# A change to a kernel

A Trainium2 kernel in raw Bass. Each change is traced through the code before it is run; then its result is given, and at the end why.

## The inputs

The reference program's inputs, by name, type and shape:

~~~text
x: float32 [8, 128, 512]
itok_B_0_23: int32 [8]
L0_cond_W: float32 [512, 512]
L0_cond_b: float32 [512]
L0_cond_lora_As: float32 [32, 512, 16]
L0_cond_lora_Bs: float32 [32, 16, 512]
L0_ffn_base_w: float32 [512, 512]
L0_ffn_base_b: float32 [512]
L0_ffn_A: float32 [64, 512]
L0_ffn_B: float32 [16, 512, 64]
L0_ffn_router_w: float32 [16, 512]
~~~

## The kernel

This version passes the check below.

~~~python
from contextlib import ExitStack
import concourse.bass as bass
from concourse import mybir
F32 = mybir.dt.float32
F32R = mybir.dt.float32r
I32 = mybir.dt.int32
ALU = mybir.AluOpType
ACT = mybir.ActivationFunctionType
AX_X = mybir.AxisListType.X
P = 128
NT = 8
D = 512
KC = D // P
R = 16
RH = 64
E = 16
SMALL = RH + E
W2N = D + SMALL
MVN = R + W2N
MVA = MVN + R
W2H = W2N // 2
MVH = MVN // 2
BANK = 512
GN = E * RH
GC = GN // P
GH = GC // 2
SLOTS = 32
AL = 2 * KC * R
LORA_SCALE = 2.0
DELTA_SCALE = 0.5
TOPW_EPS = 1e-6
HR = 4 * R
HT = HR + 2
NB = 3
FOLDS = (2, 1, 0, 3)
W_LEFT, W_RIGHT = slice(0, D // 2), slice(D // 2, D)
W2_LEFT, W2_RIGHT = slice(D, D + W2H), slice(D + W2H, D + W2N)
WARM_UP = 13
ACT_TABLES = 2
def adaln_ffn_kernel(nc, x_t, x_n, w_cat, tables, slots, b1, b2, experts, out):
    with ExitStack() as ctx:
        def sb(name, shape, dt=F32):
            return ctx.enter_context(nc.sbuf_tensor(name, shape, dt))
        def bank(name, shape=(P, D)):
            return ctx.enter_context(nc.psum_tensor(name, list(shape), F32))
        def sem(name):
            return ctx.enter_context(nc.semaphore(name))
        xt_raw = sb("xt_raw", [P, NT, KC * P])
        xn = sb("xn", [P, NT, D])
        w_raw_all = sb("w_raw_all", [P, KC * (D + W2N)])
        w_raw = w_raw_all[:, :].rearrange("p (k n) -> p k n", k=KC)
        lora_raw = sb("lora_raw", [P, NT, AL])
        exp_raw_all = sb("exp_raw_all", [P, GC * D])
        exp_raw = exp_raw_all[:, :].rearrange("p (c n) -> p c n", c=GC)
        slot_row = sb("slot_row", [1, NT], I32)
        b1_col = sb("b1_col", [P, KC])
        b2_row = sb("b2_row", [1, D])
        w_hi_all = sb("w_hi_all", [P, KC * (D + W2N)], F32R)
        w_lo_all = sb("w_lo_all", [P, KC * (D + W2N)], F32R)
        w_hi = w_hi_all[:, :].rearrange("p (k n) -> p k n", k=KC)
        w_lo = w_lo_all[:, :].rearrange("p (k n) -> p k n", k=KC)
        lb_hi = sb("lb_hi", [P, KC, NT * R], F32R)
        lb_lo = sb("lb_lo", [P, KC, NT * R], F32R)
        p_hi = sb("p_hi", [P, KC, MVA], F32R)
        p_lo = sb("p_lo", [P, KC, MVA], F32R)
        c_hi = sb("c_hi", [P, W2N], F32R)
        c_lo = sb("c_lo", [P, W2N], F32R)
        bias_part = sb("bias_part", [P, W2N])
        bp_hi = sb("bp_hi", [P, W2N], F32R)
        bp_lo = sb("bp_lo", [P, W2N], F32R)
        bias_hi = sb("bias_hi", [1, W2N], F32R)
        bias_lo = sb("bias_lo", [1, W2N], F32R)
        c_stack = sb("c_stack", [HT, NT, W2N], F32R)
        e_hi = sb("e_hi", [P, GC, D], F32R)
        e_lo = sb("e_lo", [P, GC, D], F32R)
        x_hi = sb("x_hi", [P, 2, KC, P], F32R)
        x_lo = sb("x_lo", [P, 2, KC, P], F32R)
        ident = sb("ident", [P, P])
        ones = sb("ones", [P, P], F32R)
        zeros = e_hi[:, 0, 0:2 * P]
        h_stack = sb("h_stack", [P, HT])
        ht = sb("ht", [HT, 2, P], F32R)
        routed = sb("routed", [P, 2, SMALL])
        neg_max = sb("neg_max", [P, 1])
        probs = sb("probs", [P, E + 8])
        prob_sum = sb("prob_sum", [P, 1])
        top8 = sb("top8", [P, 8])
        den0 = sb("den0", [P, 1])
        den = sb("den", [P, 1])
        rden = sb("rden", [P, 1])
        weight_rows = w_raw_all[:, 0:NB * GC * P].rearrange("p (a j n) -> p a j n", a=NB, j=GC)
        hidden = w_raw_all[:, NB * GC * P:NB * (GC + 1) * P].rearrange("p (a n) -> p a n", a=NB)
        weight_cols = w_raw_all[RH:SMALL, NB * (GC + 1) * P:NB * (GC + 2) * P].rearrange(
            "p (a n) -> p a n", a=NB)
        g = exp_raw_all[:, 0:GC * P].rearrange("p (j n) -> p j n", j=GC)
        gt_hi = w_hi_all[:, 0:2 * GC * P].rearrange("p (a j n) -> p a j n", a=2, j=GC)
        gt_lo = w_lo_all[:, 0:2 * GC * P].rearrange("p (a j n) -> p a j n", a=2, j=GC)
        spill = nc.dram_tensor("spill", (NT, 2, GC, P), F32, kind="Internal").ap()
        c_spill = nc.dram_tensor("c_spill", (2, NT, R, W2N), F32, kind="Internal").ap()
        pairs = [bank(f"pair{n}", (P, 2 * BANK)) for n in range(4)]
        ps_c = pairs[1]
        ps_b = pairs[2]
        ps_z = pairs[0:2]
        ps_d = [pairs[2][:, 0:BANK], pairs[2][:, BANK:]]
        ps_warm = pairs[3][:, BANK:BANK + 2 * P]
        ps_ht = pairs[3][0:HT, 0:P]
        ps_rt = pairs[3][0:SMALL, P:2 * P]
        rest = pairs[3][:, BANK:BANK + E + 8]
        picked = pairs[3][:, BANK + 2 * E:BANK + 3 * E]
        ps_last = [ps_d[1][:, 0:D // 2], pairs[0][:, 0:D // 2]]
        def w2_cols(ps):
            return ps[:, BANK - W2H:BANK + W2H]
        a_cols = (slice(0, R), slice(MVN, MVA))
        z_lora = (BANK - MVH, BANK + MVH - R)
        z_small = (BANK - MVH + R, BANK - MVH)
        z_base = (z_small[0] + SMALL, z_small[1] + SMALL)
        first_half = ((slice(BANK - MVH, BANK), slice(0, MVH)),
                      (slice(BANK, BANK + MVH), slice(R + MVH, MVA)))
        other_half = ((slice(BANK, BANK + MVH), slice(MVH, MVN)),
                      (slice(BANK - MVH, BANK), slice(R, R + MVH)))
        in_w = [sem(f"in_w{k}") for k in range(KC)]
        in_w2_left = sem("in_w2_left")
        in_w_left = sem("in_w_left")
        in_w2_right = sem("in_w2_right")
        in_slots = sem("in_slots")
        in_lora = sem("in_lora")
        in_b = sem("in_b")
        in_xt = [sem("in_xt_first"), sem("in_xt_next"), sem("in_xt_rest")]
        in_exp = [sem(f"in_exp{q}") for q in range(4)]
        in_xn = [sem("in_xn_first"), sem("in_xn_rest")]
        stacked = [sem(f"stacked{t}") for t in range(NT)]
        stacked_bias = sem("stacked_bias")
        c_spilled = sem("c_spilled")
        spilled = [sem(f"spilled{n}") for n in range(NB)]
        doubled = [sem(f"doubled{n}") for n in range(NB)]
        spread = [sem(f"spread{n}") for n in range(NB)]
        stored = sem("stored")
        wh_first = sem("wh_first")
        wh_left = sem("wh_left")
        wh_done = sem("wh_done")
        wl_first = sem("wl_first")
        wl_done = sem("wl_done")
        lbh_done = sem("lbh_done")
        lbl_done = sem("lbl_done")
        pe_p = sem("pe_p")
        ph_done = sem("ph_done")
        pl_done = sem("pl_done")
        pe_c = sem("pe_c")
        ch_done = sem("ch_done")
        cl_done = sem("cl_done")
        bias_step = sem("bias_step")
        bph_done = sem("bph_done")
        bpl_done = sem("bpl_done")
        pe_bias = sem("pe_bias")
        bh_done = sem("bh_done")
        bl_done = sem("bl_done")
        eh_done = sem("eh_done")
        el_pool_done = sem("el_pool_done")
        el_done = sem("el_done")
        warm = sem("warm")
        pe_warm = sem("pe_warm")
        consts = sem("consts")
        xh_done = sem("xh_done")
        lah_done = sem("lah_done")
        xl_early = sem("xl_early")
        x_done = sem("x_done")
        pe_first = sem("pe_first")
        pe_x = sem("pe_x")
        hh_done = sem("hh_done")
        hl_done = sem("hl_done")
        pe_ht = sem("pe_ht")
        ht_done = sem("ht_done")
        pe_z = sem("pe_z")
        small_done = sem("small_done")
        max_done = sem("max_done")
        exp_done = sem("exp_done")
        top_done = sem("top_done")
        top_cut = sem("top_cut")
        rest_done = sem("rest_done")
        picked_done = sem("picked_done")
        den0_done = sem("den0_done")
        den_done = sem("den_done")
        rden_done = sem("rden_done")
        weights_done = sem("weights_done")
        pe_rt = sem("pe_rt")
        wc_done = sem("wc_done")
        rt_done = sem("rt_done")
        acc_done = sem("acc_done")
        g_done = sem("g_done")
        gh_done = sem("gh_done")
        gl_done = sem("gl_done")
        pe_d = sem("pe_d")
        out_done = sem("out_done")
        block = ctx.enter_context(nc.Block())
        @block.sync
        def _(sp):
            def load_w(k):
                sp.dma_start(w_raw[:, k, :], w_cat[k]).then_inc(in_w[k], 16)
            for cols, landed in ((W2_LEFT, in_w2_left), (W_LEFT, in_w_left), (W2_RIGHT, in_w2_right),
                                 (W_RIGHT, in_w[0])):
                sp.dma_start(w_raw[:, 0, cols], w_cat[0, :, cols]).then_inc(landed, 16)
            sp.dma_start(slot_row[:, :], slots).then_inc(in_slots, 16)
            for k in range(1, KC):
                load_w(k)
            sp.dma_start(xt_raw[:, 0:2, :], x_t[:, 0:2, :]).then_inc(in_xt[0], 16)
            sp.wait_ge(in_slots, 16)
            for t in range(NT - ACT_TABLES):
                slot = sp.value_load(slot_row[0:1, t:t + 1], min_val=0, max_val=SLOTS - 1)
                src = tables[bass.ds(slot, 1), :, :].rearrange("o p n -> p (o n)")
                sp.dma_start(lora_raw[:, t, :], src).then_inc(in_lora, 16)
            for n, (part, done) in enumerate(((bias_hi, bh_done), (bias_lo, bl_done))):
                sp.wait_ge(done, 1)
                sp.dma_start(c_stack[HR + n:HR + n + 1, :, :].bitcast(F32),
                             part[0:1, :].unsqueeze(1).to_broadcast([1, NT, W2N]).bitcast(F32)
                             ).then_inc(stacked_bias, 16)
            for part, done, rows in ((c_hi, ch_done, 0), (c_lo, cl_done, 2)):
                sp.wait_ge(done, 1)
                for n in range(rows, rows + 2):
                    sp.dma_start(c_stack[n * R:(n + 1) * R, 0, :].bitcast(F32),
                                 part[0:R, :].bitcast(F32)).then_inc(stacked[0], 16)
            def stack(t):
                for n in range(2):
                    sp.dma_start(c_stack[2 * n * R:2 * (n + 1) * R, t, :].bitcast(F32),
                                 c_spill[n, t].unsqueeze(0).to_broadcast([2, R, W2N])).then_inc(stacked[t], 16)
            sp.wait_ge(c_spilled, 32)
            for t in range(1, 4):
                stack(t)
            def spread_routing(t):
                b = t % NB
                sp.wait_ge(wc_done, t + 1)
                sp.dma_start(spill[t].rearrange("a j n -> (a j) n"), weight_cols[:, b, :]).then_inc(spilled[b], 16)
                sp.wait_ge(rt_done, t + 1)
                sp.dma_start(hidden[RH:P, b, :], hidden[0:RH, b, :]).then_inc(doubled[b], 16)
                sp.wait_ge(spilled[b], 16 * (t // NB + 1))
                if t >= NB:
                    sp.wait_ge(g_done, 2 * (t - NB) + 2)
                for a in range(2):
                    sp.dma_start(weight_rows[a * RH:(a + 1) * RH, b, :, :],
                                 spill[t, a].partition_broadcast(RH)).then_inc(spread[b], 16)
            def store(t):
                sp.wait_ge(out_done, t + 1)
                sp.dma_start(out[t], xn[:, t, :]).then_inc(stored, 16)
            spread_routing(0)
            for t in range(1, NB):
                spread_routing(t)
                stack(2 * t + 2)
                stack(2 * t + 3)
            for t in range(NT - 1):
                if t >= 1:
                    store(t - 1)
                if t + NB < NT:
                    spread_routing(t + NB)
            store(NT - 2)
            for half in range(2):
                cols = slice(half * D // 2, (half + 1) * D // 2)
                sp.wait_ge(out_done, NT + half)
                sp.dma_start(out[NT - 1, :, cols], xn[:, NT - 1, cols]).then_inc(stored, 16)
            sp.wait_ge(stored, 16 * (NT + 1))
        @block.gpsimd
        def _(pool):
            pool.memset(ident[:, :], 0.0).then_inc(consts, 1)
            pool.wait_ge(consts, 1)
            pool.affine_select(out=ident[:, :], in_=ident[:, :], compare_op=ALU.not_equal, fill=1.0,
                               base=0, pattern=[[-1, P]], channel_multiplier=1).then_inc(consts, 1)
            pool.memset(ones[:, :].bitcast(F32), 1.0).then_inc(consts, 1)
            pool.memset(probs[:, E:E + 8], -1.0).then_inc(consts, 1)
            pool.memset(h_stack[:, HR:HT], 1.0).then_inc(consts, 1)
            def x_lo_part(t):
                par = t % 2
                pool.wait_ge(xh_done, t + 1)
                pool.tensor_tensor(x_lo[:, par].rearrange("p k n -> p (k n)"), xt_raw[:, t, :],
                                   x_hi[:, par].rearrange("p k n -> p (k n)").bitcast(F32),
                                   ALU.subtract).then_inc(x_done, 1)
            def lora_a_parts(t):
                cols = a_cols[t % 2]
                la = lora_raw[:, t, 0:KC * R].rearrange("p (k r) -> p k r", k=KC)
                pool.wait_ge(in_lora, 16 * NT)
                if t >= 2:
                    pool.wait_ge(pe_first, t - 1)
                pool.tensor_copy(p_hi[:, :, cols], la).then_inc(lah_done, 1)
                pool.wait_ge(lah_done, t + 1)
                pool.tensor_tensor(p_lo[:, :, cols], la, p_hi[:, :, cols].bitcast(F32),
                                   ALU.subtract).then_inc(x_done, 1)
            def split_experts_lo(q):
                js = slice(q * GC // 4, (q + 1) * GC // 4)
                pool.wait_ge(eh_done, q + 1)
                pool.tensor_tensor(e_lo[:, js, :], exp_raw[:, js, :], e_hi[:, js, :].bitcast(F32),
                                   ALU.subtract).then_inc(el_pool_done, 1)
            lora_a_parts(0)
            lora_a_parts(1)
            x_lo_part(2)
            lora_a_parts(2)
            split_experts_lo(2)
            x_lo_part(3)
            lora_a_parts(3)
            split_experts_lo(3)
            for t in range(4, NT):
                x_lo_part(t)
                lora_a_parts(t)
        @block.scalar
        def _(act):
            act.dma_start(b1_col[:, :], b1).then_inc(in_b, 16)
            act.dma_start(b2_row[:, :], b2).then_inc(in_b, 16)
            act.wait_ge(in_w_left, 16)
            nc.scalar.activation(w_hi[:, 0, W_LEFT], w_raw[:, 0, W_LEFT], ACT.Copy).then_inc(wh_left, 1)
            act.wait_ge(in_w[0], 16)
            nc.scalar.activation(w_hi[:, 0, W_RIGHT], w_raw[:, 0, W_RIGHT], ACT.Copy).then_inc(wh_done, 1)
            act.wait_ge(in_slots, 16)
            for t in range(NT - ACT_TABLES, NT):
                slot = act.value_load(slot_row[0:1, t:t + 1], min_val=0, max_val=SLOTS - 1)
                src = tables[bass.ds(slot, 1), :, :].rearrange("o p n -> p (o n)")
                act.dma_start(lora_raw[:, t, :], src).then_inc(in_lora, 16)
            for k in range(1, KC):
                act.wait_ge(in_w[k], 16)
                nc.scalar.activation(w_hi[:, k, :], w_raw[:, k, :], ACT.Copy).then_inc(wh_done, 1)
            def x_hi_part(t):
                par = t % 2
                if t >= 2:
                    act.wait_ge(pe_x, t - 1)
                nc.scalar.activation(x_hi[:, par].rearrange("p k n -> p (k n)"), xt_raw[:, t, :],
                                     ACT.Copy).then_inc(xh_done, 1)
            def split_experts(q):
                js = slice(q * GC // 4, (q + 1) * GC // 4)
                act.wait_ge(in_exp[q], 16)
                nc.scalar.activation(e_hi[:, js, :], exp_raw[:, js, :], ACT.Copy).then_inc(eh_done, 1)
            def folded_hi(n):
                act.wait_ge(pe_p, n + 1)
                nc.scalar.activation(p_hi[:, FOLDS[n], R:MVN], w2_cols(pairs[FOLDS[n]]),
                                     ACT.Copy).then_inc(ph_done, 1)
            def load_experts(q):
                js = slice(q * GC // 4, (q + 1) * GC // 4)
                act.dma_start(exp_raw[:, js, :], experts[:, js, :]).then_inc(in_exp[q], 16)
            act.wait_ge(in_xt[0], 16)
            x_hi_part(0)
            x_hi_part(1)
            load_experts(0)
            load_experts(1)
            act.dma_start(xt_raw[:, 2:4, :], x_t[:, 2:4, :]).then_inc(in_xt[1], 16)
            load_experts(2)
            act.dma_start(xn[:, 0:2, :], x_n[:, 0:2, :]).then_inc(in_xn[0], 16)
            load_experts(3)
            act.wait_ge(bias_step, KC + 1)
            nc.scalar.activation(bp_hi[:, :], bias_part[:, :], ACT.Copy).then_inc(bph_done, 1)
            folded_hi(0)
            act.wait_ge(in_lora, 16 * NT)
            nc.scalar.activation(lb_hi[:, :, :].rearrange("p k (t r) -> p t k r", t=NT),
                                 lora_raw[:, :, KC * R:AL].rearrange("p t (k r) -> p t k r", k=KC),
                                 ACT.Copy).then_inc(lbh_done, 1)
            for n in range(1, KC):
                folded_hi(n)
            act.wait_ge(pe_bias, 1)
            nc.scalar.activation(bias_hi[:, :], w2_cols(ps_b)[0:1, :], ACT.Copy).then_inc(bh_done, 1)
            act.wait_ge(pe_warm, 1)
            split_experts(0)
            split_experts(1)
            act.wait_ge(pe_c, 1)
            nc.scalar.activation(c_hi[:, :], w2_cols(ps_c), ACT.Copy).then_inc(ch_done, 1)
            for n, (part, done) in enumerate(((c_hi, ch_done), (c_lo, cl_done))):
                act.wait_ge(done, 1)
                act.dma_start(c_spill[n].rearrange("t r n -> (t r) n"),
                              part[:, :].bitcast(F32)).then_inc(c_spilled, 16)
            act.dma_start(xt_raw[:, 4:NT, :], x_t[:, 4:NT, :]).then_inc(in_xt[2], 16)
            act.dma_start(xn[:, 2:NT, :], x_n[:, 2:NT, :]).then_inc(in_xn[1], 16)
            h_parts = h_stack[:, 0:HR].rearrange("p (a b r) -> p a b r", a=2, b=2)
            def lora_hi(t):
                z = z_lora[t % 2]
                act.wait_ge(pe_first, t + 1)
                if t >= 1:
                    act.wait_ge(pe_ht, t)
                src = ps_z[t % 2][:, z:z + R].unsqueeze(1).to_broadcast([P, 2, R])
                nc.scalar.activation(h_parts[:, :, 0, :].bitcast(F32R), src, ACT.Copy, scale=LORA_SCALE).then_inc(hh_done, 1)
            def lora_t(t):
                act.wait_ge(pe_ht, t + 1)
                if t >= 2:
                    act.wait_ge(pe_z, t - 1)
                else:
                    act.wait_ge(consts, 5)
                nc.scalar.activation(ht[:, t % 2, :], ps_ht, ACT.Copy).then_inc(ht_done, 1)
            def exps(t):
                act.wait_ge(small_done, t + 1)
                act.wait_ge(max_done, t + 1)
                if t >= 1:
                    act.wait_ge(picked_done, t)
                    act.wait_ge(den0_done, t)
                else:
                    act.wait_ge(consts, 5)
                nc.scalar.activation(probs[:, 0:E], routed[:, t % 2, RH:SMALL], ACT.Exp,
                                     bias=neg_max[:, 0:1],
                                     accum_out=prob_sum[:, 0:1]).then_inc(exp_done, 1)
            def routing_rows(t):
                b = t % NB
                act.wait_ge(pe_rt, t + 1)
                if t >= NB:
                    act.wait_ge(spilled[b], 16 * (t // NB))
                    act.wait_ge(g_done, 2 * (t - NB) + 2)
                nc.scalar.activation(weight_cols[:, b, :], ps_rt[RH:SMALL, :], ACT.Copy).then_inc(wc_done, 1)
                nc.scalar.activation(hidden[0:RH, b, :], ps_rt[0:RH, :], ACT.Copy).then_inc(rt_done, 1)
            def g_hi(t, half):
                js = slice(half * GH, (half + 1) * GH)
                act.wait_ge(g_done, 2 * t + half + 1)
                if t >= 2:
                    act.wait_ge(pe_d, t - 1)
                nc.scalar.activation(gt_hi[:, t % 2, js, :], g[:, js, :], ACT.Copy).then_inc(gh_done, 1)
            lora_hi(0)
            split_experts(2)
            act.wait_ge(in_xt[1], 16)
            lora_t(0)
            x_hi_part(2)
            lora_hi(1)
            exps(0)
            lora_t(1)
            split_experts(3)
            x_hi_part(3)
            lora_hi(2)
            routing_rows(0)
            exps(1)
            act.wait_ge(in_xt[2], 16)
            lora_t(2)
            x_hi_part(4)
            lora_hi(3)
            routing_rows(1)
            exps(2)
            lora_t(3)
            g_hi(0, 0)
            g_hi(0, 1)
            lora_hi(4)
            routing_rows(2)
            exps(3)
            for t in range(NT - 1):
                if t + 5 < NT:
                    x_hi_part(t + 5)
                if t + 4 < NT:
                    lora_t(t + 4)
                g_hi(t + 1, 0)
                g_hi(t + 1, 1)
                if t + NB < NT:
                    routing_rows(t + NB)
                if t + 4 < NT:
                    exps(t + 4)
                if t + 5 < NT:
                    lora_hi(t + 5)
        @block.vector
        def _(dve):
            nc.vector.memset(zeros.bitcast(F32), 0.0).then_inc(warm, 1)
            dve.wait_ge(in_w2_left, 16)
            nc.vector.tensor_copy(w_hi[:, 0, W2_LEFT], w_raw[:, 0, W2_LEFT]).then_inc(wh_first, 1)
            dve.wait_ge(in_w2_right, 16)
            nc.vector.tensor_copy(w_hi[:, 0, W2_RIGHT], w_raw[:, 0, W2_RIGHT]).then_inc(wh_first, 1)
            dve.wait_ge(wh_first, 2)
            nc.vector.tensor_tensor(w_lo[:, 0, D:], w_raw[:, 0, D:], w_hi[:, 0, D:].bitcast(F32),
                                    ALU.subtract).then_inc(wl_first, 1)
            dve.wait_ge(wh_left, 1)
            dve.wait_ge(wh_done, 1)
            nc.vector.tensor_tensor(w_lo[:, 0, 0:D], w_raw[:, 0, 0:D], w_hi[:, 0, 0:D].bitcast(F32),
                                    ALU.subtract).then_inc(wl_done, 1)
            def bias_part_of(k):
                if k == 0:
                    dve.wait_ge(in_b, 32)
                    nc.vector.tensor_scalar(bias_part[:, :], w_raw[:, 0, D:], b1_col[:, 0:1], None,
                                            ALU.mult).then_inc(bias_step, 1)
                    dve.wait_ge(bias_step, 1)
                    nc.vector.tensor_tensor(bias_part[0:1, SMALL:], bias_part[0:1, SMALL:], b2_row[0:1, :],
                                            ALU.add).then_inc(bias_step, 1)
                else:
                    dve.wait_ge(bias_step, k + 1)
                    nc.vector.scalar_tensor_tensor(out=bias_part[:, :], in0=w_raw[:, k, D:],
                                                   scalar=b1_col[:, k:k + 1], in1=bias_part[:, :],
                                                   op0=ALU.mult, op1=ALU.add).then_inc(bias_step, 1)
            bias_part_of(0)
            for k in range(1, KC):
                dve.wait_ge(wh_done, k + 1)
                nc.vector.tensor_tensor(w_lo[:, k, :], w_raw[:, k, :], w_hi[:, k, :].bitcast(F32),
                                        ALU.subtract).then_inc(wl_done, 1)
            for k in range(1, KC):
                bias_part_of(k)
            def folded_lo(n):
                dve.wait_ge(ph_done, n + 1)
                m = FOLDS[n]
                nc.vector.tensor_tensor(p_lo[:, m, R:MVN], w2_cols(pairs[m]),
                                        p_hi[:, m, R:MVN].bitcast(F32), ALU.subtract).then_inc(pl_done, 1)
            def split_experts_lo(q):
                js = slice(q * GC // 4, (q + 1) * GC // 4)
                dve.wait_ge(eh_done, q + 1)
                nc.vector.tensor_tensor(e_lo[:, js, :], exp_raw[:, js, :], e_hi[:, js, :].bitcast(F32),
                                        ALU.subtract).then_inc(el_done, 1)
            for t in range(2):
                dve.wait_ge(xh_done, t + 1)
                nc.vector.tensor_tensor(x_lo[:, t].rearrange("p k n -> p (k n)"), xt_raw[:, t, :],
                                        x_hi[:, t].rearrange("p k n -> p (k n)").bitcast(F32),
                                        ALU.subtract).then_inc(xl_early, 1)
            dve.wait_ge(bph_done, 1)
            nc.vector.tensor_tensor(bp_lo[:, :], bias_part[:, :], bp_hi[:, :].bitcast(F32),
                                    ALU.subtract).then_inc(bpl_done, 1)
            folded_lo(0)
            dve.wait_ge(lbh_done, 1)
            nc.vector.tensor_tensor(lb_lo[:, :, :].rearrange("p k (t r) -> p t k r", t=NT),
                                    lora_raw[:, :, KC * R:AL].rearrange("p t (k r) -> p t k r", k=KC),
                                    lb_hi[:, :, :].rearrange("p k (t r) -> p t k r", t=NT).bitcast(F32),
                                    ALU.subtract).then_inc(lbl_done, 1)
            for n in range(1, KC):
                folded_lo(n)
            dve.wait_ge(bh_done, 1)
            nc.vector.tensor_tensor(bias_lo[:, :], w2_cols(ps_b)[0:1, :], bias_hi[:, :].bitcast(F32),
                                    ALU.subtract).then_inc(bl_done, 1)
            dve.wait_ge(ch_done, 1)
            nc.vector.tensor_tensor(c_lo[:, :], w2_cols(ps_c), c_hi[:, :].bitcast(F32),
                                    ALU.subtract).then_inc(cl_done, 1)
            h_parts = h_stack[:, 0:HR].rearrange("p (a b r) -> p a b r", a=2, b=2)
            def lora_lo(t):
                z = z_lora[t % 2]
                dve.wait_ge(hh_done, t + 1)
                nc.vector.scalar_tensor_tensor(
                    out=h_parts[:, :, 1, :].bitcast(F32R),
                    in0=ps_z[t % 2][:, z:z + R].unsqueeze(1).to_broadcast([P, 2, R]),
                    scalar=LORA_SCALE, in1=h_parts[:, :, 0, :],
                    op0=ALU.mult, op1=ALU.subtract).then_inc(hl_done, 1)
            def read_z(t):
                par = t % 2
                dve.wait_ge(pe_z, t + 1)
                if t >= 2:
                    dve.wait_ge(pe_rt, t - 1)
                if t >= 1:
                    dve.wait_ge(exp_done, t)
                nc.vector.tensor_copy(routed[:, par, :],
                                      ps_z[par][:, z_small[par]:z_base[par]]).then_inc(small_done, 1)
                dve.wait_ge(small_done, t + 1)
                nc.vector.tensor_reduce(neg_max[:, :], routed[:, par, RH:SMALL], AX_X, ALU.max,
                                        negate=True).then_inc(max_done, 1)
                dve.wait_ge(in_xn[0 if t < 2 else 1], 16)
                nc.vector.tensor_tensor(xn[:, t, :], ps_z[par][:, z_base[par]:z_base[par] + D], xn[:, t, :],
                                        ALU.add).then_inc(acc_done, 1)
            def route(t):
                dve.wait_ge(consts, 5)
                dve.wait_ge(exp_done, t + 1)
                nc.vector.max(top8[:, :], probs[:, :]).then_inc(top_done, 1)
                dve.wait_ge(top_done, t + 1)
                nc.vector.memset(top8[:, 2:8], -1.0).then_inc(top_cut, 1)
                nc.vector.tensor_scalar(den0[:, :], prob_sum[:, :], TOPW_EPS, top8[:, 0:1],
                                        ALU.mult, ALU.add).then_inc(den0_done, 1)
                dve.wait_ge(top_cut, t + 1)
                nc.vector.match_replace(rest, top8[:, :], probs[:, :], 0.0).then_inc(rest_done, 1)
                dve.wait_ge(den0_done, t + 1)
                nc.vector.tensor_scalar(den[:, :], den0[:, :], top8[:, 1:2], -1.0 / DELTA_SCALE,
                                        ALU.add, ALU.mult).then_inc(den_done, 1)
                dve.wait_ge(rest_done, t + 1)
                nc.vector.tensor_tensor(picked, rest[:, 0:E], probs[:, 0:E],
                                        ALU.subtract).then_inc(picked_done, 1)
                dve.wait_ge(den_done, t + 1)
                nc.vector.reciprocal(rden[:, :], den[:, :]).then_inc(rden_done, 1)
                dve.wait_ge(picked_done, t + 1)
                dve.wait_ge(rden_done, t + 1)
                nc.vector.tensor_scalar(routed[:, t % 2, RH:SMALL].rearrange("p (a j) -> p j a", a=2),
                                        picked.rearrange("p (j a) -> p j a", a=2), rden[:, 0:1],
                                        None, ALU.mult).then_inc(weights_done, 1)
            def weigh(t, half):
                b = t % NB
                js = slice(half * GH, (half + 1) * GH)
                if half == 0:
                    dve.wait_ge(doubled[b], 16 * (t // NB + 1))
                    dve.wait_ge(spread[b], 32 * (t // NB + 1))
                    if t == 0:
                        dve.wait_ge(el_done, 2)
                        dve.wait_ge(el_pool_done, 2)
                if t >= 1:
                    dve.wait_ge(gh_done, 2 * (t - 1) + half + 1)
                    dve.wait_ge(gl_done, 2 * (t - 1) + half + 1)
                nc.vector.tensor_tensor(g[:, js, :], weight_rows[:, b, js, :],
                                        hidden[:, b, :].unsqueeze(1).to_broadcast([P, GH, P]),
                                        ALU.mult).then_inc(g_done, 1)
            def g_lo(t, half):
                js = slice(half * GH, (half + 1) * GH)
                dve.wait_ge(gh_done, 2 * t + half + 1)
                nc.vector.tensor_tensor(gt_lo[:, t % 2, js, :], g[:, js, :],
                                        gt_hi[:, t % 2, js, :].bitcast(F32),
                                        ALU.subtract).then_inc(gl_done, 1)
            def finish(t):
                dve.wait_ge(pe_d, t + 1)
                dve.wait_ge(acc_done, t + 1)
                nc.vector.tensor_tensor(xn[:, t, :], ps_d[t % 2], xn[:, t, :], ALU.add).then_inc(out_done, 1)
            split_experts_lo(0)
            lora_lo(0)
            split_experts_lo(1)
            read_z(0)
            lora_lo(1)
            route(0)
            read_z(1)
            lora_lo(2)
            route(1)
            read_z(2)
            lora_lo(3)
            route(2)
            weigh(0, 0)
            weigh(0, 1)
            g_lo(0, 0)
            g_lo(0, 1)
            lora_lo(4)
            read_z(3)
            route(3)
            for t in range(NT - 1):
                if t >= 1:
                    finish(t - 1)
                weigh(t + 1, 0)
                weigh(t + 1, 1)
                g_lo(t + 1, 0)
                g_lo(t + 1, 1)
                if t + 4 < NT:
                    read_z(t + 4)
                    route(t + 4)
                if t + 5 < NT:
                    lora_lo(t + 5)
            finish(NT - 2)
            for half in range(2):
                cols = slice(half * D // 2, (half + 1) * D // 2)
                dve.wait_ge(pe_d, NT + half)
                dve.wait_ge(acc_done, NT)
                nc.vector.tensor_tensor(xn[:, NT - 1, cols], ps_last[half], xn[:, NT - 1, cols],
                                        ALU.add).then_inc(out_done, 1)
        @block.tensor
        def _(pe):
            def mm(out_ap, lhs, rhs, first, last):
                return nc.tensor.matmul(out_ap, lhs, rhs, start=first, stop=last)
            def halves(pair, lo_col, border, lhs, rhs, first, last):
                mm(pair[:, lo_col:BANK], lhs, rhs[:, 0:border], first, last)
                n = rhs.shape[-1] - border
                return mm(pair[:, BANK:BANK + n], lhs, rhs[:, border:], first, last)
            pe.wait_ge(warm, 1)
            for _ in range(WARM_UP):
                last = mm(ps_warm, zeros[:, 0:P], zeros, True, True)
            last.then_inc(pe_warm, 1)
            def fold_pass(m, k, lhs, rhs, first, last):
                return halves(pairs[m], BANK - W2H, W2H, lhs[:, k, m * P:(m + 1) * P],
                              rhs[:, k, D:], first, last)
            def fold_first(m, out_cols, cols):
                mm(pairs[m][:, out_cols], w_hi[:, 0, m * P:(m + 1) * P], w_hi[:, 0, cols], True, False)
            pe.wait_ge(wh_first, 1)
            pe.wait_ge(wh_left, 1)
            fold_first(0, slice(BANK - W2H, BANK), W2_LEFT)
            fold_first(1, slice(BANK - W2H, BANK), W2_LEFT)
            pe.wait_ge(wh_first, 2)
            fold_first(0, slice(BANK, BANK + W2H), W2_RIGHT)
            fold_first(1, slice(BANK, BANK + W2H), W2_RIGHT)
            pe.wait_ge(wh_done, 1)
            for m in range(KC // 2, KC):
                fold_pass(m, 0, w_hi, w_hi, True, False)
            pe.wait_ge(wl_first, 1)
            for m in range(KC):
                fold_pass(m, 0, w_hi, w_lo, False, False)
            pe.wait_ge(wl_done, 1)
            for m in range(KC):
                fold_pass(m, 0, w_lo, w_hi, False, False)
            for k in range(1, KC - 1):
                pe.wait_ge(wh_done, k + 1)
                for m in range(KC):
                    fold_pass(m, k, w_hi, w_hi, False, False)
                pe.wait_ge(wl_done, k + 1)
                for m in range(KC):
                    fold_pass(m, k, w_hi, w_lo, False, False)
                    fold_pass(m, k, w_lo, w_hi, False, False)
            def fold_last(m):
                fold_pass(m, KC - 1, w_hi, w_hi, False, False)
                fold_pass(m, KC - 1, w_hi, w_lo, False, False)
                fold_pass(m, KC - 1, w_lo, w_hi, False, True).then_inc(pe_p, 1)
            pe.wait_ge(wh_done, KC)
            pe.wait_ge(wl_done, KC)
            for m in FOLDS:
                fold_last(m)
            pe.wait_ge(consts, 5)
            pe.wait_ge(bph_done, 1)
            pe.wait_ge(bpl_done, 1)
            pe.wait_ge(pl_done, 1)
            halves(ps_b, BANK - W2H, W2H, ones[:, :], bp_hi[:, :], True, False)
            halves(ps_b, BANK - W2H, W2H, ones[:, :], bp_lo[:, :], False, True).then_inc(pe_bias, 1)
            pe.wait_ge(lbh_done, 1)
            pe.wait_ge(lbl_done, 1)
            pe.wait_ge(pl_done, 2)
            for k in range(KC):
                for n, (lhs, rhs) in enumerate(((lb_hi, w_hi), (lb_hi, w_lo), (lb_lo, w_hi))):
                    last = halves(ps_c, BANK - W2H, W2H, lhs[:, k, :], rhs[:, k, D:],
                                  k == 0 and n == 0, k == KC - 1 and n == 2)
            last.then_inc(pe_c, 1)
            def x_first(t):
                if t < 2:
                    pe.wait_ge(xl_early, t + 1)
                    pe.wait_ge(x_done, t + 1)
                else:
                    pe.wait_ge(x_done, 2 * t)
                if t >= 2:
                    pe.wait_ge(acc_done, t - 1)
                elif t == 1:
                    pe.wait_ge(cl_done, 1)
                out_cols, cols = first_half[t % 2]
                x_side(t, out_cols, cols).then_inc(pe_first, 1)
            def x_other(t):
                out_cols, cols = other_half[t % 2]
                x_side(t, out_cols, cols).then_inc(pe_x, 1)
            def x_side(t, out_cols, cols):
                par = t % 2
                for k in range(KC):
                    if t == 0 and k == 0:
                        pe.wait_ge(pl_done, KC)
                    for n, (lhs, rhs) in enumerate(((x_hi, p_hi), (x_hi, p_lo), (x_lo, p_hi))):
                        last = mm(ps_z[par][:, out_cols], lhs[:, par, k, :], rhs[:, k, cols],
                                  k == 0 and n == 0, k == KC - 1 and n == 2)
                return last
            def lora_transpose(t):
                pe.wait_ge(hh_done, t + 1)
                pe.wait_ge(hl_done, t + 1)
                if t == 0:
                    pe.wait_ge(pl_done, KC)
                else:
                    pe.wait_ge(ht_done, t)
                if t >= 2:
                    pe.wait_ge(rt_done, t - 1)
                nc.tensor.transpose(ps_ht, h_stack[:, :], ident[:, :]).then_inc(pe_ht, 1)
            def lora_product(t):
                par = t % 2
                pe.wait_ge(ht_done, t + 1)
                pe.wait_ge(stacked[t], 64 if t == 0 else 32)
                if t == 0:
                    pe.wait_ge(stacked_bias, 32)
                border = BANK - z_small[par]
                nc.tensor.matmul(ps_z[par][:, z_small[par]:BANK], ht[:, par, :], c_stack[:, t, 0:border],
                                 start=False, stop=True, skip_group_check=True)
                nc.tensor.matmul(ps_z[par][:, BANK:BANK + W2N - border], ht[:, par, :], c_stack[:, t, border:],
                                 start=False, stop=True, skip_group_check=True).then_inc(pe_z, 1)
            def routing_transpose(t):
                pe.wait_ge(weights_done, t + 1)
                if t >= 1:
                    pe.wait_ge(rt_done, t)
                pe.wait_ge(ht_done, min(t + 2, NT))
                nc.tensor.transpose(ps_rt, routed[:, t % 2, :], ident[:, :]).then_inc(pe_rt, 1)
            def experts_product(t, chunks, out_ap, cols):
                par = t % 2
                for c in chunks:
                    if c in (0, GH):
                        pe.wait_ge(gh_done, 2 * t + (1 if c == 0 else 2))
                        pe.wait_ge(gl_done, 2 * t + (1 if c == 0 else 2))
                    for n, (lhs, rhs) in enumerate(((gt_hi, e_hi), (gt_hi, e_lo), (gt_lo, e_hi))):
                        last = mm(out_ap, lhs[:, par, c, :], rhs[:, c, cols],
                                  c == 0 and n == 0, c == GC - 1 and n == 2)
                if chunks[-1] == GC - 1:
                    last.then_inc(pe_d, 1)
            def iteration(t):
                def experts_part(*chunks):
                    experts_product(t, chunks, ps_d[t % 2], slice(0, D))
                if t + 4 < NT:
                    x_other(t + 4)
                if t >= 2:
                    pe.wait_ge(out_done, t - 1)
                experts_part(0)
                if t + 4 < NT:
                    lora_transpose(t + 4)
                experts_part(1, 2, 3)
                if t + NB < NT:
                    routing_transpose(t + NB)
                experts_part(4, 5)
                if t + 4 < NT:
                    lora_product(t + 4)
                experts_part(6)
                if t + 5 < NT:
                    x_first(t + 5)
                experts_part(7)
            x_first(0)
            x_other(0)
            lora_transpose(0)
            x_first(1)
            lora_product(0)
            x_other(1)
            lora_transpose(1)
            x_first(2)
            lora_product(1)
            routing_transpose(0)
            x_other(2)
            lora_transpose(2)
            x_first(3)
            lora_product(2)
            routing_transpose(1)
            x_other(3)
            lora_transpose(3)
            x_first(4)
            lora_product(3)
            routing_transpose(2)
            pe.wait_ge(eh_done, 4)
            pe.wait_ge(el_done, 2)
            pe.wait_ge(el_pool_done, 2)
            pe.wait_ge(bl_done, 1)
            for t in range(NT - 1):
                iteration(t)
            pe.wait_ge(acc_done, NT - 1)
            pe.wait_ge(out_done, NT - 2)
            for half in range(2):
                experts_product(NT - 1, range(GC), ps_last[half], slice(half * D // 2, (half + 1) * D // 2))
def kernel(x, itok_B_0_23, L0_cond_W, L0_cond_b, L0_cond_lora_As, L0_cond_lora_Bs, L0_ffn_base_w,
           L0_ffn_base_b, L0_ffn_A, L0_ffn_B, L0_ffn_router_w):
    import numpy as np
    import concourse.bacc as bacc
    from concourse.bass_utils import run_bass_kernel_spmd
    c = np.ascontiguousarray
    x = np.asarray(x)
    x_t = c(x.reshape(NT, P, KC, P).transpose(3, 0, 2, 1).reshape(P, NT, KC * P))
    x_n = c(x.transpose(1, 0, 2))
    w2 = np.concatenate([np.asarray(L0_ffn_A).T, np.asarray(L0_ffn_router_w).T,
                         np.asarray(L0_ffn_base_w).T], axis=1)
    w_cat = c(np.concatenate([np.asarray(L0_cond_W), w2], axis=1).reshape(KC, P, D + W2N))
    a = np.asarray(L0_cond_lora_As).reshape(SLOTS, KC, P, R).transpose(0, 2, 1, 3).reshape(SLOTS, P, KC * R)
    b = np.asarray(L0_cond_lora_Bs).reshape(SLOTS, R, KC, P).transpose(0, 3, 2, 1).reshape(SLOTS, P, KC * R)
    tables = c(np.concatenate([a, b], axis=2))
    ex = np.asarray(L0_ffn_B).transpose(0, 2, 1).reshape(GC, P, D)
    arrays = {
        "x_t": x_t, "x_n": x_n, "w_cat": w_cat, "tables": tables,
        "slots": c(np.asarray(itok_B_0_23).reshape(1, NT)),
        "b1": c(np.asarray(L0_cond_b).reshape(KC, P).T), "b2": c(np.asarray(L0_ffn_base_b).reshape(1, D)),
        "experts": c(ex.transpose(1, 0, 2)),
    }
    nc = bacc.Bacc("TRN2", target_bir_lowering=False, num_devices=1)
    aps = [nc.dram_tensor(n, v.shape, mybir.dt.from_np(v.dtype), kind="ExternalInput").ap()
           for n, v in arrays.items()]
    out = nc.dram_tensor("out", (NT, P, D), F32, kind="ExternalOutput").ap()
    adaln_ffn_kernel(nc, *aps, out)
    r = run_bass_kernel_spmd(nc, [arrays], core_ids=[0])
    return r.results[0]["out"]
~~~

## The check

Each version is built for the chip and then run in the instruction-level simulator with its race detector on. The run must end, and the outputs must be finite and agree with the reference within bounds. A version can fail by a data race, a semaphore race, a deadlock, NaN or inf, wrong values, a read of memory that it has not written, or a refusal by the build. The simulator fills memory that was never written with NaN and refuses most reads of bytes that still belong to an earlier tile.

## Change 1, to the kernel above

~~~diff
--- before.py
+++ after.py
@@ -96,7 +96,7 @@
         gt_hi = w_hi_all[:, 0:2 * GC * P].rearrange("p (a j n) -> p a j n", a=2, j=GC)
         gt_lo = w_lo_all[:, 0:2 * GC * P].rearrange("p (a j n) -> p a j n", a=2, j=GC)
         spill = nc.dram_tensor("spill", (NT, 2, GC, P), F32, kind="Internal").ap()
-        c_spill = nc.dram_tensor("c_spill", (2, NT, R, W2N), F32, kind="Internal").ap()
+        c_spill = nc.dram_tensor("c_spill", (NT, R, 4, W2N), F32, kind="Internal").ap()
         pairs = [bank(f"pair{n}", (P, 2 * BANK)) for n in range(4)]
         ps_c = pairs[1]
         ps_b = pairs[2]
@@ -127,7 +127,7 @@
         in_b = sem("in_b")
         in_xt = [sem("in_xt_first"), sem("in_xt_next"), sem("in_xt_rest")]
         in_exp = [sem(f"in_exp{q}") for q in range(4)]
-        in_xn = [sem("in_xn_first"), sem("in_xn_rest")]
+        in_xn = [sem("in_xn_first"), sem("in_xn_next"), sem("in_xn_rest")]
         stacked = [sem(f"stacked{t}") for t in range(NT)]
         stacked_bias = sem("stacked_bias")
         c_spilled = sem("c_spilled")
@@ -202,6 +202,8 @@
             sp.dma_start(slot_row[:, :], slots).then_inc(in_slots, 16)
             for k in range(1, KC):
                 load_w(k)
+            sp.dma_start(b1_col[:, :], b1).then_inc(in_b, 16)
+            sp.dma_start(b2_row[:, :], b2).then_inc(in_b, 16)
             sp.dma_start(xt_raw[:, 0:2, :], x_t[:, 0:2, :]).then_inc(in_xt[0], 16)
             sp.wait_ge(in_slots, 16)
             for t in range(NT - ACT_TABLES):
@@ -216,15 +218,12 @@
             for part, done, rows in ((c_hi, ch_done, 0), (c_lo, cl_done, 2)):
                 sp.wait_ge(done, 1)
                 for n in range(rows, rows + 2):
-                    sp.dma_start(c_stack[n * R:(n + 1) * R, 0, :].bitcast(F32),
+                    sp.dma_start(c_stack[n:HR:4, 0, :].bitcast(F32),
                                  part[0:R, :].bitcast(F32)).then_inc(stacked[0], 16)
-            def stack(t):
-                for n in range(2):
-                    sp.dma_start(c_stack[2 * n * R:2 * (n + 1) * R, t, :].bitcast(F32),
-                                 c_spill[n, t].unsqueeze(0).to_broadcast([2, R, W2N])).then_inc(stacked[t], 16)
             sp.wait_ge(c_spilled, 32)
-            for t in range(1, 4):
-                stack(t)
+            for t in range(1, NT):
+                sp.dma_start(c_stack[0:HR, t, :].bitcast(F32),
+                             c_spill[t].rearrange("r m n -> (r m) n")).then_inc(stacked[t], 16)
             def spread_routing(t):
                 b = t % NB
                 sp.wait_ge(wc_done, t + 1)
@@ -240,11 +239,8 @@
             def store(t):
                 sp.wait_ge(out_done, t + 1)
                 sp.dma_start(out[t], xn[:, t, :]).then_inc(stored, 16)
-            spread_routing(0)
-            for t in range(1, NB):
+            for t in range(NB):
                 spread_routing(t)
-                stack(2 * t + 2)
-                stack(2 * t + 3)
             for t in range(NT - 1):
                 if t >= 1:
                     store(t - 1)
@@ -299,8 +295,6 @@
                 lora_a_parts(t)
         @block.scalar
         def _(act):
-            act.dma_start(b1_col[:, :], b1).then_inc(in_b, 16)
-            act.dma_start(b2_row[:, :], b2).then_inc(in_b, 16)
             act.wait_ge(in_w_left, 16)
             nc.scalar.activation(w_hi[:, 0, W_LEFT], w_raw[:, 0, W_LEFT], ACT.Copy).then_inc(wh_left, 1)
             act.wait_ge(in_w[0], 16)
@@ -357,11 +351,10 @@
             nc.scalar.activation(c_hi[:, :], w2_cols(ps_c), ACT.Copy).then_inc(ch_done, 1)
             for n, (part, done) in enumerate(((c_hi, ch_done), (c_lo, cl_done))):
                 act.wait_ge(done, 1)
-                act.dma_start(c_spill[n].rearrange("t r n -> (t r) n"),
-                              part[:, :].bitcast(F32)).then_inc(c_spilled, 16)
-            act.dma_start(xt_raw[:, 4:NT, :], x_t[:, 4:NT, :]).then_inc(in_xt[2], 16)
-            act.dma_start(xn[:, 2:NT, :], x_n[:, 2:NT, :]).then_inc(in_xn[1], 16)
-            h_parts = h_stack[:, 0:HR].rearrange("p (a b r) -> p a b r", a=2, b=2)
+                act.dma_start(c_spill[:, :, 2 * n:2 * n + 2, :].rearrange("t r a n -> (t r) a n"),
+                              part[:, :].unsqueeze(1).to_broadcast([P, 2, W2N]).bitcast(F32)
+                              ).then_inc(c_spilled, 16)
+            h_parts = h_stack[:, 0:HR].rearrange("p (r a b) -> p a b r", a=2, b=2)
             def lora_hi(t):
                 z = z_lora[t % 2]
                 act.wait_ge(pe_first, t + 1)
@@ -405,6 +398,8 @@
             split_experts(2)
             act.wait_ge(in_xt[1], 16)
             lora_t(0)
+            act.dma_start(xt_raw[:, 4:NT, :], x_t[:, 4:NT, :]).then_inc(in_xt[2], 16)
+            act.dma_start(xn[:, 2:4, :], x_n[:, 2:4, :]).then_inc(in_xn[1], 16)
             x_hi_part(2)
             lora_hi(1)
             exps(0)
@@ -423,6 +418,7 @@
             lora_t(3)
             g_hi(0, 0)
             g_hi(0, 1)
+            act.dma_start(xn[:, 4:NT, :], x_n[:, 4:NT, :]).then_inc(in_xn[2], 16)
             lora_hi(4)
             routing_rows(2)
             exps(3)
@@ -466,12 +462,11 @@
                     nc.vector.scalar_tensor_tensor(out=bias_part[:, :], in0=w_raw[:, k, D:],
                                                    scalar=b1_col[:, k:k + 1], in1=bias_part[:, :],
                                                    op0=ALU.mult, op1=ALU.add).then_inc(bias_step, 1)
-            bias_part_of(0)
             for k in range(1, KC):
                 dve.wait_ge(wh_done, k + 1)
                 nc.vector.tensor_tensor(w_lo[:, k, :], w_raw[:, k, :], w_hi[:, k, :].bitcast(F32),
                                         ALU.subtract).then_inc(wl_done, 1)
-            for k in range(1, KC):
+            for k in range(KC):
                 bias_part_of(k)
             def folded_lo(n):
                 dve.wait_ge(ph_done, n + 1)
@@ -483,29 +478,30 @@
                 dve.wait_ge(eh_done, q + 1)
                 nc.vector.tensor_tensor(e_lo[:, js, :], exp_raw[:, js, :], e_hi[:, js, :].bitcast(F32),
                                         ALU.subtract).then_inc(el_done, 1)
+            folded_lo(0)
+            dve.wait_ge(bph_done, 1)
+            nc.vector.tensor_tensor(bp_lo[:, :], bias_part[:, :], bp_hi[:, :].bitcast(F32),
+                                    ALU.subtract).then_inc(bpl_done, 1)
+            folded_lo(1)
+            dve.wait_ge(lbh_done, 1)
+            nc.vector.tensor_tensor(lb_lo[:, :, :].rearrange("p k (t r) -> p t k r", t=NT),
+                                    lora_raw[:, :, KC * R:AL].rearrange("p t (k r) -> p t k r", k=KC),
+                                    lb_hi[:, :, :].rearrange("p k (t r) -> p t k r", t=NT).bitcast(F32),
+                                    ALU.subtract).then_inc(lbl_done, 1)
+            for n in range(2, KC):
+                folded_lo(n)
             for t in range(2):
                 dve.wait_ge(xh_done, t + 1)
                 nc.vector.tensor_tensor(x_lo[:, t].rearrange("p k n -> p (k n)"), xt_raw[:, t, :],
                                         x_hi[:, t].rearrange("p k n -> p (k n)").bitcast(F32),
                                         ALU.subtract).then_inc(xl_early, 1)
-            dve.wait_ge(bph_done, 1)
-            nc.vector.tensor_tensor(bp_lo[:, :], bias_part[:, :], bp_hi[:, :].bitcast(F32),
-                                    ALU.subtract).then_inc(bpl_done, 1)
-            folded_lo(0)
-            dve.wait_ge(lbh_done, 1)
-            nc.vector.tensor_tensor(lb_lo[:, :, :].rearrange("p k (t r) -> p t k r", t=NT),
-                                    lora_raw[:, :, KC * R:AL].rearrange("p t (k r) -> p t k r", k=KC),
-                                    lb_hi[:, :, :].rearrange("p k (t r) -> p t k r", t=NT).bitcast(F32),
-                                    ALU.subtract).then_inc(lbl_done, 1)
-            for n in range(1, KC):
-                folded_lo(n)
             dve.wait_ge(bh_done, 1)
             nc.vector.tensor_tensor(bias_lo[:, :], w2_cols(ps_b)[0:1, :], bias_hi[:, :].bitcast(F32),
                                     ALU.subtract).then_inc(bl_done, 1)
             dve.wait_ge(ch_done, 1)
             nc.vector.tensor_tensor(c_lo[:, :], w2_cols(ps_c), c_hi[:, :].bitcast(F32),
                                     ALU.subtract).then_inc(cl_done, 1)
-            h_parts = h_stack[:, 0:HR].rearrange("p (a b r) -> p a b r", a=2, b=2)
+            h_parts = h_stack[:, 0:HR].rearrange("p (r a b) -> p a b r", a=2, b=2)
             def lora_lo(t):
                 z = z_lora[t % 2]
                 dve.wait_ge(hh_done, t + 1)
@@ -526,7 +522,7 @@
                 dve.wait_ge(small_done, t + 1)
                 nc.vector.tensor_reduce(neg_max[:, :], routed[:, par, RH:SMALL], AX_X, ALU.max,
                                         negate=True).then_inc(max_done, 1)
-                dve.wait_ge(in_xn[0 if t < 2 else 1], 16)
+                dve.wait_ge(in_xn[min(t // 2, 2)], 16)
                 nc.vector.tensor_tensor(xn[:, t, :], ps_z[par][:, z_base[par]:z_base[par] + D], xn[:, t, :],
                                         ALU.add).then_inc(acc_done, 1)
             def route(t):
~~~

### Trace

1. The diff, hunk by hunk.
 - `c_spill` goes from (2, NT, R, W2N) to (NT, R, 4, W2N).
 - `in_xn` gains a third semaphore.
 - The `b1`/`b2` loads move from the ACT queue to the SP queue, on `in_b`.
 - In `c_stack`, table 0 is written with partition step 4. `stack(t)`, which issued two DMAs per table, is replaced by one DMA for each t in 1..7 on `stacked[t]`, and the later `stack` calls are dropped.
 - The `c_spill` writes on ACT become two-copy broadcasts. `h_parts` becomes "(r a b)".
 - The `xt_raw[4:]` load moves after `lora_t(0)`. The `xn` load is split into 2:4 and 4:8.
 - On DVE, `bias_part_of(0)` moves after the `w_lo` parts. `folded_lo`, `bp_lo`, `lb_lo` and the early `x_lo` parts are reordered.
 - `read_z` waits on `in_xn[min(t // 2, 2)]`.

2. Row layout of `c_stack`. For table 0, n=0,1 write `c_hi` to rows 0,4,..60 and 1,5,..61, and n=2,3 write `c_lo` to rows 2,6,..62 and 3,7,..63. So row 4r+m holds hi for m=0,1 and lo for m=2,3. `c_spill[:, :, 2*n:2*n+2, :]` puts hi at m=0,1 and lo at m=2,3, and "r m n -> (r m) n" gives the same row 4r+m. `h_parts` puts column 4r+2a+b at [a, b, r]; b=0 is h hi and b=1 is h lo. Column 4r+2a+b therefore meets hi for a=0 and lo for a=1, so all four products appear. The values agree.

3. Shapes and legality. `c_stack[n:64:4, 0, :]` has 16 rows, equal to `part[0:R, :]`. Its partition step is in dim 0. The Trainium skill's DMA page warns of mis-addressing only when a non-leading dim steps partitions. It does not say outright that a leading step of 4 is accepted in a DMA, so a small doubt about the build stays. The `c_spill` write merges t with stride 16·4·592 and r with stride 4·592; these merge cleanly into 128 rows, matched by [128, 2, 592]. The compute outputs on `h_stack` keep dim 0 at one row per step, with free steps 2 and 4, in bounds of 64.

4. Do the strided writes overlap each other or the bias rows? The four row sets are disjoint, and `bias_hi`/`bias_lo` go to rows 64 and 65. Tables 1..7 use other free offsets. No shared byte is written twice.

5. Is `c_spill` complete before it is read? ACT issues two DMAs, each +16 on `c_spilled`, and SP holds at `sp.wait_ge(c_spilled, 32)`, the full total. That wait comes before the new loop, so the DRAM read is ordered.

6. Counts on `stacked`. Table 0: four DMAs of +16 give 64, and PE waits for 64. Table 1: the new loop `for t in range(1, NT)` issues a single `sp.dma_start(c_stack[0:HR, t, :]...).then_inc(stacked[t], 16)`, so `stacked[1]` ends at 16. The former `stack(t)` ran `for n in range(2)` and gave 32. Is the wait changed to match? The PE line is `pe.wait_ge(stacked[t], 64 if t == 0 else 32)` in `lora_product`, and no hunk touches it. Does anything else increment `stacked[1]`? The bias DMAs use `stacked_bias`, and the table-0 DMAs use `stacked[0]`. The calls `stack(2 * t + 2)` and `stack(2 * t + 3)` are removed. Nothing supplies the other 16.

7. Following it on PE: `x_first(0)`, `x_other(0)`, `lora_transpose(0)`, `x_first(1)`, `lora_product(0)` (64 reached, `stacked_bias` 32 reached), `x_other(1)`, `lora_transpose(1)`, `x_first(2)`, then `lora_product(1)` waits for `stacked[1] >= 32` with 16 as its final value. `pe_z` stops at 1. DVE stops in `read_z(1)` at `dve.wait_ge(pe_z, 2)`. `routing_transpose(0)` comes later in PE order, so `pe_rt` stays 0, ACT's `routing_rows(0)` blocks, `wc_done` stays 0 and SP blocks in `spread_routing(0)`. The middle table 4 and the last table 7 show the same 16 against 32.

8. Is there a fault or an earlier stop before that point? The moved `b1`/`b2` loads still give `in_b` 32, and `bias_part_of(0)` waits for 32. DVE reaches `bias_part_of(0)` after `w_lo` parts that wait on `wh_done` 2..4; ACT gives those before its `bias_step` KC+1 = 5 wait. The bias steps total 1+1+3 = 5, so that wait is met.

9. Reordered splits. ACT's order is `bp_hi`, `folded_hi(0)`, `lb_hi`, `folded_hi(1)` and on. DVE's `folded_lo(0)` needs `ph_done` 1, then `bp_lo` needs `bph_done`, `folded_lo(1)` needs `ph_done` 2, and `lb_lo` needs `lbh_done`. ACT waits for no DVE result inside that stretch, so there is no cycle. PE's bias product still waits for `bph_done`, `bpl_done` and `pl_done` 1, and FOLDS[0] is 2, the pair that `ps_b` uses. `ps_c` waits for `pl_done` 2, where FOLDS[1] is 1.

10. Early `x_lo` parts now come after the folds. `x_first(0)` still waits for `xl_early` 1. `x_hi_part(2)` waits for `pe_x` 1, which follows PE's reads. The overwrite of `x_lo` parity 0 by Pool waits for `xh_done` 3, behind the same `pe_x`. This is closed.

11. Moved loads. `xt_raw[:, 4:NT]` is issued after `lora_t(0)` and read after `act.wait_ge(in_xt[2], 16)`; Pool reads it behind `xh_done` 5. For `xn`, t=0,1 use semaphore 0, t=2,3 use semaphore 1, and t=4..7 use semaphore 2, each matching the slice loaded. The 4:8 load sits after `g_hi(0, 1)`, and DVE needs it first in `read_z(4)`, after `g_lo(0, 1)` and `read_z(3)`, so no cycle forms there.

12. Weighing. The shortage on `stacked[1..7]` depends on no schedule: every run reaches `lora_product(1)` with 16 of 32. The layout, the DRAM ordering and the moved loads hold. The only rival is a build or detector objection to the step-4 partition slice, which nothing supports. The forecast is that the run hangs with PE stuck on `stacked[1]`.

Verdict before the run: it deadlocks (chance of passing: 2 in 100).

### Result

The version deadlocked.

~~~text
DeadlockException: Deadlock detected!
simulate(): machine quiescent with 12 timeline(s) still parked — deadlock:
  Core 0: PE is stuck at I-1199 (Matmult, kernel.py:718): stacked1 (Sem121) is 16 and must be >= 32. Everything found on this core that adds to it has run; SP I-159 (DMACopy, kernel.py:225) is the last in program order.
  Core 0: DVE is stuck at I-650 (EventSemaphore, just before kernel.py:520): pe_z (Sem175) is 1 and must be >= 2. PE I-1200 (Matmult, kernel.py:720) would add 1, but comes 1 instruction after I-1199, where PE is stuck; 6 more instructions would add to it.
  Core 0: SP is stuck at I-167 (DMACopy, kernel.py:230): wc_done (Sem188) is 0 and must be >= 1. ACT I-415 (Activation, kernel.py:389) would add 1, but ACT is stuck at it; 7 more instructions would add to it.
  Core 0: PL is stuck at I-283 (TensorTensor, kernel.py:267): xh_done (Sem165) is 4 and must be >= 5. ACT I-427 (Activation, kernel.py:314) would add 1, but comes 7 instructions after I-415, where ACT is stuck; 3 more instructions would add to it.
  Core 0: AC
~~~

## Trying a fix

Step 6 found it: PE at I-1199 needs `stacked1` at 32 and has 16, all that the single DMA per table gives. The DVE, SP and PL entries follow; the ACT one is cut. The repair must lower the wait to 16 for every table 1 to 7.

~~~diff
--- before.py
+++ after.py
@@ -712,5 +712,5 @@
                 par = t % 2
                 pe.wait_ge(ht_done, t + 1)
-                pe.wait_ge(stacked[t], 64 if t == 0 else 32)
+                pe.wait_ge(stacked[t], 64 if t == 0 else 16)
                 if t == 0:
                     pe.wait_ge(stacked_bias, 32)
~~~

Sixteen is the full completion count of the one DMA that fills rows 0 to 63 of each later table, so the wait still covers all data. Table 0 keeps 64 from four DMAs. The risk is a fault past `lora_product(1)`, where this version never ran: the regrouped `c_spill` rows or the late `xn` loads. Both agree with their readers and waits in the code, so a pass is very likely. Chance of passing: 95 in 100.

The patched version passed the check.

The pass confirms that 16 is the right count for tables 1 to 7 and that no second fault was hidden behind the stall in this check; the patched version was not run on a chip. The patch cures the fault: PE still waits for the full increment of the one DMA that fills rows 0 to 63 of its table. It adds no order and gives up no part of the change. The printed code shows no other wait on `stacked` to mend.

## Why change 1 failed

A wait for more than the sum of all increments on its semaphore is never met. The rule comes from the code and the message. Before the change, the two DMAs that `stack(t)` issued for each table supplied the full count. The lowered wait is still a full completion count, which by the Trainium skill's DMA page means that all the data has landed. A chip would hang too, since the same count is missing there (not run).

The trace in hindsight. The forecast before the run was right. Steps 6 and 7 decided it, and they hold. The doubt of step 3, whether the build takes the partition step of 4 in `c_stack[n:HR:4, 0, :]`, is settled for the build and the simulator, since the patched version passes with that line. The pass also supports steps 2 and 8 to 11 on the layout, the reordered splits and the moved loads, though no run tested any of them alone. The trace named no second fault, and none showed.

To carry over. When a change merges several DMAs on one semaphore into fewer, recount the increments for each index and compare them with every wait on that semaphore, including waits on another engine that the diff does not touch.
